# A change to a kernel

A Trainium2 kernel in raw Bass for eight cores. Each change is traced through the code before it is run; then its result is given, and at the end why.

## The inputs

From the reference program:

~~~python
kernel_name = 'mk_seq_preln_d4_jaxref_r8_8fc7a2'
~~~

The reference program's inputs, by name, type and shape, before any split over the cores:

~~~text
L0_attn_x: float32 [4, 512, 128]
L0_attn_g1: float32 [128]
L0_attn_b1: float32 [128]
L0_attn_Wqkv_a: float32 [128, 384]
L0_attn_bqkv_a: float32 [384]
L0_attn_Wp_a: float32 [128, 128]
L0_attn_bp_a: float32 [128]
L0_attn_Wqkv_s: float32 [128, 384]
L0_attn_bqkv_s: float32 [384]
L0_attn_Wo_s: float32 [128, 128]
L0_attn_bo_s: float32 [128]
L0_attn_Wo: float32 [128, 128]
L0_attn_bo: float32 [128]
L0_attn_gm: float32 [128]
L0_attn_bm: float32 [128]
L0_attn_W1: float32 [128, 512]
L0_attn_b1m: float32 [512]
L0_attn_W2: float32 [512, 128]
L0_attn_b2m: float32 [128]
L0_ffn_gate_w: float32 [8, 128]
L0_ffn_experts_gate_up: float32 [8, 352, 128]
L0_ffn_experts_down: float32 [8, 128, 176]
L0_ffn_shared_gate_w: float32 [352, 128]
L0_ffn_shared_up_w: float32 [352, 128]
L0_ffn_shared_down_w: float32 [128, 352]
L0_ffn_shared_expert_gate_w: float32 [1, 128]
L1_attn_ln_g: float32 [128]
L1_attn_ln_b: float32 [128]
L1_attn_qkv_w: float32 [384, 128]
L1_attn_qkv_b: float32 [384]
L1_attn_gate_w: float32 [128, 128]
L1_attn_gate_b: float32 [128]
L1_attn_proj_w: float32 [128, 128]
L1_attn_proj_b: float32 [128]
L1_ffn_gate_w: float32 [16, 128]
L1_ffn_gate_bias: float32 [16]
L1_ffn_Wg: float32 [16, 64, 128]
L1_ffn_Wu: float32 [16, 64, 128]
L1_ffn_Wd: float32 [16, 128, 64]
L1_ffn_Ws_g: float32 [128, 128]
L1_ffn_Ws_u: float32 [128, 128]
L1_ffn_Ws_d: float32 [128, 128]
L2_attn_ln_w: float32 [128]
L2_attn_ln_b: float32 [128]
L2_attn_Wi: float32 [64, 128]
L2_attn_bi: float32 [64]
L2_attn_Wf: float32 [64, 128]
L2_attn_bf: float32 [64]
L2_attn_Wz: float32 [64, 128]
L2_attn_bz: float32 [64]
L2_attn_Wo: float32 [64, 128]
L2_attn_bo: float32 [64]
L2_attn_Wp: float32 [128, 64]
L2_attn_bp: float32 [128]
L2_ffn_W_fc: float32 [512, 128]
L2_ffn_W_proj: float32 [128, 512]
L3_attn_wq: float32 [128, 128]
L3_attn_bq: float32 [128]
L3_attn_wk: float32 [128, 128]
L3_attn_bk: float32 [128]
L3_attn_wv: float32 [128, 128]
L3_attn_bv: float32 [128]
L3_attn_wo: float32 [128, 128]
L3_attn_bo: float32 [128]
L3_ffn_router_w: float32 [128, 8]
L3_ffn_router_b: float32 [8]
L3_ffn_w1: float32 [8, 128, 512]
L3_ffn_b1: float32 [8, 512]
L3_ffn_gate: float32 [8, 512]
L3_ffn_w2: float32 [8, 512, 128]
L3_ffn_b2: float32 [8, 128]
L3_ffn_sw1: float32 [128, 256]
L3_ffn_sb1: float32 [256]
L3_ffn_sgate: float32 [256]
L3_ffn_sw2: float32 [256, 128]
L3_ffn_sb2: float32 [128]
L3_ffn_shared_weight: float32 []
L3_ffn_ln_g: float32 [128]
L3_ffn_ln_b: float32 [128]
~~~

## The kernel

This version passes the check below. Parts that the changes do not touch are left out, as marked.

~~~python
from contextlib import ExitStack
import numpy as np
import concourse.bass as bass
from concourse import mybir
F32 = mybir.dt.float32
BF16 = mybir.dt.bfloat16
ALU = mybir.AluOpType
ACT = mybir.ActivationFunctionType
AX = mybir.AxisListType
P = 128
B, L, D, H = 4, 512, 128, 16
CORES = 8
# ... lines 13 to 28 left out
M_ROW = 96
# ... lines 30 to 39 left out
        self.at, self.parts, self.n = {}, [], 0
# ... lines 41 to 44 left out
        self.at[name] = (self.n, array.shape[1], array.shape[0])
# ... lines 46 to 49 left out
        for (at, n, r), a in zip(self.at.values(), self.parts):
# ... lines 51 to 80 left out
    current = np.where(k <= q, 0.0, NEG)
# ... lines 82 to 138 left out
        a.put(n, g["L2_attn_" + n].T)
    for n in ("bi", "bf", "bz", "bo"):
        a.put(n, g["L2_attn_" + n])
    a.put("Wp", g["L2_attn_Wp"].T)
    a.put("ln_w", g["L2_attn_ln_w"])
    a.put("ln_b", g["L2_attn_ln_b"])
    a.put("W_fc", g["L2_ffn_W_fc"].T)
    a.put("W_proj", g["L2_ffn_W_proj"].T.reshape(4, P, D).transpose(1, 0, 2).reshape(P, 4 * D))
    rows.put("bp", g["L2_attn_bp"][None])
    a = w["L3"]
    a.put("f_wq", g["L3_attn_wq"][:, ho])
    a.put("f_wk", g["L3_attn_wk"][:, ho])
    a.put("f_wv", g["L3_attn_wv"])
    a.put("f_bq", g["L3_attn_bq"][ho])
    a.put("f_bk", g["L3_attn_bk"][ho])
    a.put("wo", g["L3_attn_wo"])
    a.put("router3", g["L3_ffn_router_w"])
    a.put("router3_b", np.broadcast_to(g["L3_ffn_router_b"][None], (P, 8)))
    a.put("gate", np.concatenate([columns(P, g["L3_ffn_gate"].reshape(-1)), columns(P, g["L3_ffn_sgate"])], 1))
    a.put("b1", np.concatenate([columns(P, g["L3_ffn_b1"].reshape(-1)), columns(P, g["L3_ffn_sb1"])], 1))
    a.put("b2", np.concatenate([g["L3_ffn_b2"], g["L3_ffn_sb2"][None]], 0))
    a.put("shared_w", np.broadcast_to(g["L3_ffn_shared_weight"].reshape(1, 1), (P, 1)))
    a.put("ln_g3", np.broadcast_to(g["L3_ffn_ln_g"][None], (P, D)))
    a.put("ln_b3", np.broadcast_to(g["L3_ffn_ln_b"][None], (P, D)))
    rows.put("f_bv", g["L3_attn_bv"][None])
    rows.put("bo3", g["L3_attn_bo"][None])
    rows.put("ones", np.ones((1, P), np.float32))
    def blocks_in(m):
        return m.reshape(P, -1, P)
    def blocks_out(m):
        return m.reshape(-1, P, D).transpose(1, 0, 2).reshape(P, -1)
    def padded(m, n):
        out = np.zeros((m.shape[0], n), m.dtype)
        out[:, :m.shape[1]] = m
        return out
    streams = {}
    n0 = MOE["L0"]["blocks"] * P
    gu = g["L0_ffn_experts_gate_up"]
    gate = padded(np.concatenate([gu[:, :176].reshape(-1, D), g["L0_ffn_shared_gate_w"]], 0).T, n0)
    up = padded(np.concatenate([gu[:, 176:].reshape(-1, D), g["L0_ffn_shared_up_w"]], 0).T, n0)
    down = padded(np.concatenate([g["L0_ffn_experts_down"].transpose(1, 0, 2).reshape(D, -1),
                                  g["L0_ffn_shared_down_w"]], 1), n0)
    streams["L0"] = (np.concatenate([blocks_in(gate), blocks_in(up)], 2).reshape(P, -1), blocks_out(down.T))
    gate = np.concatenate([g["L1_ffn_Wg"].reshape(-1, D), g["L1_ffn_Ws_g"]], 0).T
    up = np.concatenate([g["L1_ffn_Wu"].reshape(-1, D), g["L1_ffn_Ws_u"]], 0).T
    down = np.concatenate([g["L1_ffn_Wd"].transpose(1, 0, 2).reshape(D, -1), g["L1_ffn_Ws_d"]], 1)
    streams["L1"] = (np.concatenate([blocks_in(gate), blocks_in(up)], 2).reshape(P, -1), blocks_out(down.T))
    w1 = np.concatenate([g["L3_ffn_w1"].transpose(1, 0, 2).reshape(D, -1), g["L3_ffn_sw1"]], 1)
    w2 = np.concatenate([g["L3_ffn_w2"].reshape(-1, D), g["L3_ffn_sw2"]], 0)
    streams["L3"] = (w1, blocks_out(w2))
    arrays, at = {}, {}
    for n, wall in w.items():
        arrays["w" + n] = wall.array(P, np.float32)
        at[n] = wall.at
    arrays["rows"] = rows.array(1, np.float32)
    at["rows"] = rows.at
    arrays["cf"], at["cf"], arrays["cb"], at["cb"] = constants()
    arrays["ones_rows"] = bf16_bits(np.ones((3, H * L), np.float32))
    for n, (into, out_of) in streams.items():
        arrays["in" + n], arrays["down" + n] = into, out_of
    for n, hot in expanders().items():
        arrays["hot" + n] = hot
    per_core = []
    for core in range(CORES):
        seq, part = divmod(core, CORES_PER_SEQ)
        own = np.zeros((P, CORES_PER_SEQ), np.float32)
        own[:, part] = 1.0
        tiles = g["L0_attn_x"][seq].reshape(NT, P, D).transpose(1, 0, 2).reshape(P, NT * D)
        per_core.append({"x": np.ascontiguousarray(tiles), "own": own})
    return {k: np.ascontiguousarray(v) for k, v in arrays.items()}, at, per_core
class Link:
    def __init__(self, eng, sem):
        self.eng, self.sem, self.n = eng, sem, 0
    def __call__(self, instruction):
        self.n += 1
        instruction.then_inc(self.sem, 1)
        self.eng.wait_ge(self.sem, self.n)
def program(nc, T, at, shapes):
    with ExitStack() as ctx:
        def sb(name, shape, dt=F32):
# ... lines 219 to 225 stand in the diff
        def S(name):
            if name in ONCE:
                return ONCE[name]
            if name not in phase["sems"]:
                phase["sems"][name] = phase["open"].enter_context(nc.semaphore(name.replace(".", "_")))
            return phase["sems"][name]
        def begin_phase():
            phase["sems"], phase["open"], phase["block"] = {}, ExitStack(), ExitStack()
            return phase["block"].enter_context(nc.Block())
        def end_phase(last=False):
            phase["block"].close()
            if last:
                phase["open"].close()
                return
            numbers = sorted(x.num for x in phase["sems"].values())
            assert numbers == list(range(numbers[0], numbers[0] + len(numbers)))
            nc.all_engine_barrier(sems_to_clear=range(numbers[0], numbers[-1] + 1))
            phase["open"].close()
        PS = ctx.enter_context(nc.psum_tensor("PS", [P, 8, 512], F32))
        X = sb("X", [P, NT, D])
        XO = sb("XO", [P, OWN_TILES, D])
        OWN_IN = sb("OWN_IN", [P, CORES_PER_SEQ])
        A = sb("A", [P, NT, D])
        A2 = sb("A2", [P, NT, D])
        AT = sb("AT", [P, L])
        XS, OUT, QN = A2[:, 0:OWN_TILES, :], A2[:, OWN_TILES:, :], AT[:, 0:OWN]
        NTT = sb("NTT", [P, L])
        T0 = sb("T0", [P, L])
        T1 = sb("T1", [P, L])
        T2 = sb("T2", [P, L])
        T3 = sb("T3", [P, L])
        OT = sb("OT", [P, L])
        QK_A = sb("QK_A", [P, H, 2, L], BF16)
        QK = {"a": QK_A, "f": QK_A}
        QM = sb("QM", [P, NT, 4, P])
        V_A, V_S = (sb("V_" + n, [P, NT, H, VW]) for n in "AS")
        QS, KS = ({a: qk[:, :, i, :] for a, qk in QK.items()} for i in range(2))
        V = {"a": V_A, "s": V_S, "l": V_S, "f": V_A}
        PARTS = sb("PARTS", [P, 6, L], BF16)
        BIG = sb("BIG", [P, GROUPS, L])
        PR = sb("PR", [P, 8, 512])
        SM = PR[:, 4:6, :]
        N_WALL = {n: shapes["w" + n][1] for n in ("L0", "L1", "L2", "L3")}
        WALL = {n: sb("wall_" + n, [P, N_WALL[n]]) for n in ("L0", "L1", "L3")}
        assert N_WALL["L2"] <= N_WALL["L0"]
        WALL["L2"] = WALL["L0"][:, 0:N_WALL["L2"]]
        N_INTO, N_DOWN = ({n: shapes[kind + n][1] for n in MOE} for kind in ("in", "down"))
        EARLY = sb("EARLY", [P, N_INTO["L0"] + N_DOWN["L0"]])
        assert N_DOWN["L3"] <= N_INTO["L0"] + N_DOWN["L0"]
        INTO = {"L0": EARLY[:, 0:N_INTO["L0"]], "L1": sb("into_L1", [P, N_INTO["L1"]]),
                "L3": sb("into_L3", [P, N_INTO["L3"]])}
        DOWN = {"L0": EARLY[:, N_INTO["L0"]:], "L1": sb("down_L1", [P, N_DOWN["L1"]]), "L3": EARLY[:, 0:N_DOWN["L3"]]}
        HOT = {n: sb("hot_" + n, list(shapes["hot" + n]), BF16) for n in MOE}
        CF = sb("CF", [P, shapes["cf"][1]])
        CB = sb("CB", [P, shapes["cb"][1]], BF16)
        ROWS = sb("ROWS", [1, shapes["rows"][1]])
        CT = sb("CT", [51, L], BF16)
        C32 = sb("C32", [9, OWN])
        GM = sb("GM", [P, NT])
        stats = sb("stats", [P, NT, 6])
        moments = sb("moments", [P, NT, 2])
        small = sb("small", [P, 8, NT])
        MASKED = sb("MASKED", [P, 2, 512], BF16)
        MX = sb("MX", [P, 2, 8])
        MXR = sb("MXR", [P, 2, 8])
        MP = sb("MP", [P, 2, 3 * 8], BF16)
        MR = sb("MR", [3 * 8, P], BF16)
        CW = sb("CW", [P, NT, 17])
        CWR = sb("CWR", [P, NT, 17])
        CP = sb("CP", [P, NT * 3 * 17], BF16)
        b1g = sb("b1g", [P, MOE["L3"]["blocks"]])
        vec = sb("vec", [P, 4])
        def all_parts(a):
            if a == "a":
                return BIG[:, :, :].rearrange("p g t -> p (g t)").bitcast(BF16).rearrange("p (n t) -> p n t", t=L)
            return PARTS
        def parts_of(a, which, i):
            return all_parts(a)[:, 3 * which + i, :]
        def words(a, which):
            return QK[a][:, :, :, :].rearrange("p h i t -> p (h i t)").bitcast(F32).rearrange(
                "p (h i t) -> p h i t", h=H, i=2)[:, :, which, :]
# ... lines 307 to 333 left out
        NORMS = {
# ... lines 335 to 341 left out
            "n3": (X, NT, [(A, NTT, None)]),
# ... lines 343 to 346 left out
        TILES_AT, TURNED_AT, RSTD_AT = {}, {}, {}
        for _k, (_src, _nt, _to) in NORMS.items():
            if _k in ("n0", "n2"):
                _tiles = _turned = _rstds = 0
            TILES_AT[_k], TURNED_AT[_k], RSTD_AT[_k] = _tiles, _turned, _rstds
# ... lines 352 to 358 left out
        def vector_norm(v, k, link, before=None):
# ... lines 360 to 376 left out
            for pos, which in enumerate(RSTDS[k]):
                dst = A2 if which == "second" else tok(T1) if k == "n0m" else A
                rstd = 5 if which == "second" else 1
                for hf in range(HALVES):
                    v.wait_ge(S("norm_rstd"), RSTD_AT[k] + len(RSTDS[k]) * hf + pos + 1)
# ... lines 382 to 384 left out
        def gpsimd_norm(g, k):
            nt = NORMS[k][1]
            for hf in range(HALVES):
                ts = slice(nt // HALVES * hf, nt // HALVES * (hf + 1))
                for pos, which in enumerate(RSTDS[k]):
                    var, factor = (0, 1) if which == "first" else (4, 5)
                    g.wait_ge(S("norm_var"), RSTD_AT[k] + len(RSTDS[k]) * hf + pos + 1)
                    g.tensor_tensor(small[:, factor, ts], small[:, var, ts], small[:, 7, ts], ALU.pow
                                    ).then_inc(S("norm_rstd"), 1)
        WARM = {"n0m": 11, "n0f": 9, "n1": 13, "n1f": 10, "n2": 5, "n2f": 12, "n3": 12, "n3f": 6, "a.s1": 8, "f.s1": 24,
# ... lines 395 to 399 left out
        def tensor_norm(pe, k):
            _, nt, results = NORMS[k]
            if k in WARM:
                keep_warm(pe, k, 3 if k == "n3" else 6)
# ... lines 404 to 424 left out
        FROM = {"a": "n0", "s": "n0", "l": "n1", "f": "n3"}
# ... lines 426 to 432 left out
        def tensor_qkv(pe, a):
            lay = LAYER[a]
            if a == "a":
                pe.wait_ge(S("wall_L0_first"), 16)
# ... lines 437 to 490 left out
        def vector_v(v, a, hf):
            v.wait_ge(S(a + ".v"), hf + 1)
            if a in ("a", "s"):
                v.wait_ge(S("v_ready"), 2 if a == "a" else 4)
# ... lines 495 to 565 left out
        def gpsimd_parts(g, chain, step):
# ... lines 567 to 574 left out
            else:
# ... lines 576 to 579 left out
                for j in (first, first + 1):
                    g.tensor_scalar(spread_queries(hf, j), queries(hf), only(j), None, ALU.mult
                                    ).then_inc(S("s.spread"), 1)
        def vector_qk(v, a, link):
# ... lines 584 to 586 left out
            if a == "f":
                wait_norm(v, "n3", 2)
# ... lines 589 to 609 left out
            if a == "l":
                gated(0)
                gated(1)
                for hf in range(HALVES):
                    elu(hf)
                    for j in (2, 3):
                        v.tensor_scalar(spread_queries(hf, j), queries(hf), only(j), None, ALU.mult
                                        ).then_inc(S("l.spread"), 1)
# ... lines 618 to 629 left out
        def stack(eng, a, hf, groups):
            c = half(hf)
            if a == "a" and hf == 0:
                eng.wait_ge(S("zero_a"), 2)
# ... lines 634 to 645 left out
        STEPS, UNITS = 8, 4
        ALL_UNITS = STEPS * UNITS
        PER = {"a": 2, "f": 1}
# ... lines 649 to 716 left out
            act.wait_ge(S(a + ".m_turned"), step + 1)
            if step >= 1:
                act.wait_ge(S(a + ".m_in"), 16 * step)
            r = 3 * HEADS[a]
            act.activation(MR[0:r, :], bank(7).bitcast(BF16)[0:r, 0:P], ACT.Copy).then_inc(S(a + ".m_rows"), 1)
        def sync_max(sp, a):
            for step in range(STEPS):
                t, first = place(a, step)
                sp.wait_ge(S(a + ".m_rows"), step + 1)
                sp.dma_start(QS[a][M_ROW:M_ROW + 3, first:first + HEADS[a], query_tile(a, t)], MR[0:3 * HEADS[a], :]
                             ).then_inc(S(a + ".m_in"), 16)
        def score_2(pe, a, n):
            step, u = divmod(n, UNITS)
            t, first = place(a, step)
            b = 3 + n % 2
            if u == 0:
                pe.wait_ge(S(a + ".m_in"), 16 * (step + 1))
            if n >= 2:
                pe.wait_ge(S(a + ".exp"), n - 1)
            if a == "a":
                pe.matmul(bank(b), cb("ident"), cb("mask_k0" if t == 0 else "mask_k"), start=True, stop=True,
                          skip_group_check=True)
                for j in range(2):
                    h = first + 2 * u + j
                    for c in range(1 if t == 0 else 0, 2):
                        last = pe.matmul(PS[:, b, 256 * j + 128 * c:256 * j + 128 * (c + 1)],
                                         KS[a][:, h, tile(t - 1 + c)], QS[a][:, h, tile(t)],
                                         start=False, stop=True, skip_group_check=True)
            else:
                for j in range(4):
                    last = pe.matmul(PS[:, b, tile(j)], KS[a][:, first + j, tile(u)],
                                     QS[a][:, first + j, query_tile(a, t)],
                                     start=True, stop=True, skip_group_check=True)
            last.then_inc(S(a + ".s2"), 1)
        def exp_2(act, a, n):
            act.wait_ge(S(a + ".s2"), n + 1)
            if n >= 8:
                act.wait_ge(S(a + ".pv"), (n - 8) // PER[a] + 1)
            act.activation(PR[:, n % 8, :], bank(3 + n % 2), ACT.Exp, scale=SCALE).then_inc(S(a + ".exp"), 1)
        def values(pe, a, i):
            o, k = divmod(i, 4)
            pe.wait_ge(S(a + ".exp"), (i + 1) * PER[a])
            if i == 0:
                pe.wait_ge(S(a + ".v_in"), HALVES)
            if k == 0 and o >= 2:
                pe.wait_ge(S(a + ".out"), o - 1)
            if a == "a":
                for c in range(1 if o == 0 else 0, 2):
                    for j in range(4):
                        u = 2 * i + j // 2
                        last = pe.matmul(PS[32 * j:32 * j + 32, 5 + o % 2, tile(k)], V[a][:, o - 1 + c, 4 * k + j, :],
                                         PR[:, u % 8, 256 * (j % 2) + 128 * c:256 * (j % 2) + 128 * (c + 1)],
                                         start=(c == 1 if o == 0 else c == 0), stop=(c == 1),
                                         tile_position=(0, 32 * j))
            else:
                for j in range(4):
                    last = pe.matmul(PS[32 * j:32 * j + 32, 5 + o % 2, 0:P], V[a][:, k, place(a, o)[1] + j, :],
                                     PR[:, i % 8, tile(j)], start=(k == 0), stop=(k == NT - 1),
                                     tile_position=(0, 32 * j))
            last.then_inc(S(a + ".pv"), 1)
        def copy_out(act, a, o):
            act.wait_ge(S(a + ".pv"), 4 * (o + 1))
            if o == 0:
                for hf in range(HALVES):
                    wait_stacked(act, a, hf)
            if a == "a":
                i = act.activation(BIG[:, :, tile(o)], bank(5 + o % 2).rearrange("p (g q) -> p g q", g=GROUPS), ACT.Copy)
            else:
                t, first = place(a, o)
                i = act.activation(BIG[:, first // 4, tile(t)], PS[:, 5 + o % 2, 0:P], ACT.Copy)
            i.then_inc(S(a + ".out"), 1)
        def steps(a):
            for s in range(-LEAD[a], ALL_UNITS):
                one = s + LEAD[a]
                turn = one // UNITS - 1 if one % UNITS == TURN[a] and one >= UNITS and one // UNITS <= STEPS else None
                yield s, (one if one < ALL_UNITS else None), turn
        def tensor_softmax(pe, a):
            pe.wait_ge(S("cb_in"), 16)
            pe.wait_ge(S("ones_in"), 16)
            pe.wait_ge(S(a + ".p0"), both(a, 1))
# ... lines 797 to 803 stand in the diff
                if a == "a" and s == 0:
                    pe.wait_ge(S("s.v_in"), HALVES)
                if one == (ALL_UNITS // HALVES if a == "a" else 0):
                    wait_stacked(pe, a, 1)
                if s < 0:
                    keep_warm(pe, "lead", 3)
                if one is not None:
                    score_1(pe, a, one)
                if turn is not None:
                    turn_max(pe, a, turn)
                if s >= 0:
                    score_2(pe, a, s)
                    if s % PER[a] == PER[a] - 1 and s >= PER[a]:
                        values(pe, a, s // PER[a] - 1)
                if s == 3 * ALL_UNITS // 4 + 1:
                    tensor_gather(pe, a, 0)
                if s == ALL_UNITS - 3 and a == "a":
                    tensor_gather(pe, a, 1)
            values(pe, a, ALL_UNITS // PER[a] - 1)
            if a == "f":
                tensor_gather(pe, a, 1)
        def scalar_softmax(act, a):
            every = 4 * PER[a]
            for s, _, turn in steps(a):
                if turn is not None:
                    copy_max(act, a, turn)
                if s >= 0:
                    exp_2(act, a, s)
                    if s % every == PER[a] + 1 and s >= every:
                        copy_out(act, a, s // every - 1)
            copy_out(act, a, ALL_UNITS // every - 1)
        def vector_softmax(v, a, link):
            for n in range(ALL_UNITS):
                max_1(v, a, n)
            for step in range(2):
                vector_gather(v, a, step, link)
        PRODUCTS = (0, 1, 7, 5)
        K_TURNED = (4, 6)
        def wait_spread(pe, a, hf):
            if a == "s":
                pe.wait_ge(S("s.spread"), 4 * (hf + 1))
            else:
                pe.wait_ge(S("l.spread"), 2 * (hf + 1))
                pe.wait_ge(S("l.spread_too"), 2 * (hf + 1))
            pe.wait_ge(S(a + ".f"), both(a, hf))
        def tensor_turn_k(pe, a, hf):
            pe.wait_ge(S(a + ".f"), both(a, hf))
            if hf == 0:
                pe.wait_ge(S(a + ".v_in"), 1)
            elif a == "s":
                pe.wait_ge(S("a.sum"), HALVES)
            for t in range(TPH):
                last = pe.transpose(PS[:, K_TURNED[hf], tile(t)], T1[:, tile(TPH * hf + t)], cf("ident"))
            last.then_inc(S(a + ".k_turned"), 1)
        def tensor_linear_products(pe, a, i):
            n, g = divmod(i, GROUPS)
            rows = slice(32 * g, 32 * (g + 1))
            if g == 0 and n % TPH == 0:
                wait_spread(pe, a, n // TPH)
            if i >= 4:
                pe.wait_ge(S(a + ".masked"), i - 3)
            if i == 2 and a == "s":
                pe.wait_ge(S("a.sum"), HALVES)
            if i == 3:
                pe.wait_ge(S(a + ".v_in"), HALVES)
            pe.matmul(bank(PRODUCTS[i % 4]), T1[rows, tile(n)], QM[rows, n, :, :].rearrange("p j q -> p (j q)"),
                      start=True, stop=True, tile_position=(32 * g, 0)).then_inc(S(a + ".s"), 1)
        def tensor_linear_start(pe, a):
            if a == "l":
                pe.wait_ge(S("l.z"), 1)
                keep_warm(pe, "l.turn", 0)
            tensor_turn_k(pe, a, 0)
            if a == "s":
                pe.wait_ge(S("a.ot"), 1)
            tensor_linear_products(pe, a, 0)
            tensor_linear_products(pe, a, 1)
        def tensor_linear(pe, a):
            def through(n, g):
                i = GROUPS * n + g
                o = 2 + n % 2
# ... lines 884 to 895 left out
                last.then_inc(S(a + ".pv"), 1)
# ... lines 897 to 924 left out
        def vector_linear(v, a, link):
            mask = cf("causal").unsqueeze(1).to_broadcast([P, 4, P])
            for n in range(NT):
                for g in range(GROUPS):
                    i = GROUPS * n + g
                    v.wait_ge(S(a + ".s"), i + 1)
                    if i >= 4:
                        v.wait_ge(S(a + ".pv"), i - 3)
# ... lines 933 to 937 left out
                if n < NT - 1:
                    v.wait_ge(S(a + ".state"), n + 1)
                    if n >= 1:
                        v.wait_ge(S(a + ".pv"), GROUPS * n)
# ... lines 942 to 948 left out
        def scalar_linear(act, a):
            for n in range(NT):
                act.wait_ge(S(a + ".pv"), GROUPS * (n + 1))
# ... lines 952 to 969 left out
        def tensor_gather(pe, a, step):
# ... lines 971 to 979 left out
            elif step == 0:
                pe.wait_ge(S(a + ".max"), ALL_UNITS)
            elif step == 1 and a == "a":
                pe.wait_ge(S("a.m_rows"), STEPS)
            else:
                pe.wait_ge(S(a + ".exp"), ALL_UNITS)
# ... lines 986 to 1346 left out
                link(v.tensor_reduce(r1, sc, AX.X, ALU.add))
                link(v.reciprocal(r1, r1))
                link(v.tensor_tensor(sc, sc, by_row(r1), ALU.mult))
                if m == "L0":
                    v.wait_ge(S("L0.sw"), 1)
                    v.tensor_scalar(small[:, 6, :], small[:, 6, :], 1.0, None, ALU.add)
                top_of(v, link, sc, 8, 2, sel, nt)
                if m == "L0":
                    v.tensor_tensor(CW[:, :, 0:8], sel, sc, ALU.mult)
                    link(v.reciprocal(CW[:, :, 8], small[:, 6, :]))
                else:
                    link(v.tensor_tensor(sel, sel, sc, ALU.mult))
                    link(v.tensor_reduce(r1, sel, AX.X, ALU.add))
                    link(v.reciprocal(r1, r1))
                    link(v.tensor_tensor(CW[:, 0:nt, 0:8], sel, by_row(r1), ALU.mult))
                    v.wait_ge(S("L3.sw"), 1)
                    link(v.tensor_copy(CW[:, 0:nt, 8], vec[:, 0:1].to_broadcast([P, nt])))
            cp = parts_by_tile(m).rearrange("p t (a e) -> p t a e", a=3)
            cw, left = CW[:, 0:nt, 0:E1], CWR[:, 0:nt, 0:E1]
            link(v.tensor_copy(cp[:, :, 0, :], cw))
            link(v.tensor_tensor(left, cw, cp[:, :, 0, :], ALU.subtract))
            link(v.tensor_copy(cp[:, :, 1, :], left))
            v.tensor_tensor(cp[:, :, 2, :], left, cp[:, :, 1, :], ALU.subtract).then_inc(S(m + ".cp"), 1)
        def scalar_route(act, m):
            lg, sc, _, tmp = route_views(m)
            act.wait_ge(S(m + ".lg"), 1)
            act.activation(sc, tmp, ACT.Sigmoid if m == "L1" else ACT.Exp).then_inc(S(m + ".sg"), 1)
            if m == "L0":
                act.activation(small[:, 6, :], lg[:, :, 8], ACT.Exp, scale=-1.0).then_inc(S("L0.sw"), 1)
        def SPIKES(n):
            return PR[:, 6 + n % 2, :].bitcast(BF16)[:, HALF * (n // 2 % 2):HALF * (n // 2 % 2 + 1)]
        N = 64
        LOG_IN, LOG_KEEP, IN_GATE, KEEP_GATE = (t[0:N, :] for t in (T0, T1, T2, T3))
        STABLE = big[0:N, 0:L + 1]
        Z_IN, Z_OUT = big[0:N, 2 * L:3 * L], big[0:N, 3 * L:4 * L]
        CELL, CELL_TANH = T0[0:N, :], T1[0:N, :]
        WALL_FIRST = at["L0"]["first"][0]
        CF_FIRST = at["cf"]["causal"][0]
        block = begin_phase()
        @block.sync
        def _(sp):
            sp.dma_start(flat(X), T["x"]).then_inc(S("x_in"), 16)
            sp.dma_start(WALL["L0"][:, 0:WALL_FIRST], T["wL0"][:, 0:WALL_FIRST]).then_inc(S("wall_L0_first"), 16)
            sp.dma_start(CB[:, :], T["cb"]).then_inc(S("cb_in"), 16)
            sp.dma_start(CF[:, CF_FIRST:], T["cf"][:, CF_FIRST:]).then_inc(S("cf_in"), 16)
            sp.dma_start(WALL["L0"][:, WALL_FIRST:], T["wL0"][:, WALL_FIRST:]).then_inc(S("wall_L0"), 16)
            sp.wait_ge(S("zero_a"), 2)
            sp.dma_start(KS["a"][M_ROW:M_ROW + 3, :, :], T["ones_rows"].rearrange("p (h t) -> p h t", h=H)
                         ).then_inc(S("ones_in"), 16)
            for hf in range(HALVES):
                stack(sp, "a", hf, BY_SYNC)
            sync_max(sp, "a")
        @block.gpsimd
        def _(g):
            chain = Link(g, S("gpsimd_chain"))
            def bring_first(m):
                g.dma_start(INTO[m][:, :], T["in" + m]).then_inc(S("experts_" + m), 16)
                g.dma_start(HOT[m][:, :], T["hot" + m]).then_inc(S("experts_" + m), 16)
            def bring_down(m):
                g.dma_start(DOWN[m][:, :], T["down" + m]).then_inc(S("experts_" + m), 16)
            def bring_wall(m):
                g.dma_start(WALL[m][:, :], T["w" + m]).then_inc(S("wall_" + m), 16)
            g.memset(small[:, 7, :], -0.5).then_inc(S("half_ready"), 1)
            g.memset(words("a", 0), 0.0).then_inc(S("zero_a"), 1)
            g.wait_ge(S("half_ready"), 1)
            def set_values(values_in, n):
                g.memset(values_in[:, :, :, :], 0.0).then_inc(S("v_ready"), 1)
                g.wait_ge(S("v_ready"), n + 1)
                g.memset(values_in[:, :, :, E], 1.0).then_inc(S("v_ready"), 1)
            gpsimd_norm(g, "n0")
            set_values(V_A, 0)
            for hf in range(HALVES):
                stack(g, "a", hf, BY_GPSIMD)
            set_values(V_S, 2)
            gpsimd_max(g, "a", chain)
            g.wait_ge(S("a.m_in"), 16 * STEPS)
            bring_first("L0")
            bring_down("L0")
            bring_wall("L1")
            bring_first("L1")
# ... lines 1427 to 1432 stand in the diff
            gpsimd_norm(g, "n1")
            g.wait_ge(S("L0.logits"), 1)
            bring_wall("L2")
            g.wait_ge(S("L0.down"), MOE["L0"]["blocks"])
            bring_down("L3")
            gpsimd_norm(g, "n1f")
            gpsimd_experts(g, "L1")
            g.wait_ge(S("n1f_first"), NT)
            g.tensor_tensor(flat(X), flat(X), flat(A), ALU.add).then_inc(S("x_plus_norm"), 1)
        @block.scalar
        def _(act):
            link = Link(act, S("scalar_chain"))
            act.dma_start(CF[:, 0:CF_FIRST], T["cf"][:, 0:CF_FIRST]).then_inc(S("ident_in"), 16)
            act.dma_start(ROWS[:, :], T["rows"]).then_inc(S("rows_in"), 16)
            act.dma_start(OWN_IN[:, :], T["own"]).then_inc(S("own_in"), 16)
            act.wait_ge(S("half_ready"), 1)
            act.wait_ge(S("wall_L0_first"), 16)
            scalar_norm(act, "n0")
            scalar_qk(act, "a")
            act.wait_ge(S("wall_L0"), 16)
            scalar_qk(act, "s")
            scalar_softmax(act, "a")
            for hf in range(HALVES):
                act.wait_ge(S("a.proj"), hf + 1)
                act.activation(flat(A2)[:, half(hf)], hbank(6 + hf), ACT.Identity, bias=w("L0", "bp_a")
                               ).then_inc(S("a.sum"), 1)
            scalar_linear(act, "s")
            scalar_ready(link, ACT.Gelu)
            scalar_norm(act, "n0m")
            for n in range(8):
                hf, m = divmod(n, 4)
                act.wait_ge(S("mlp.up"), n + 1)
                act.activation(BIG[:, m, half(hf)], hbank(m), ACT.Gelu, bias=w("L0", "b1m", m, m + 1)
                               ).then_inc(S("mlp.gelu"), 1)
            scalar_ready(link, ACT.Exp)
            scalar_norm(act, "n0f")
            scalar_route(act, "L0")
            scalar_experts(act, "L0")
            act.wait_ge(S("wall_L1"), 16)
            scalar_ready(link, ACT.Sigmoid)
            scalar_norm(act, "n1")
            scalar_qk(act, "l")
            scalar_linear(act, "l")
            scalar_ready(link, ACT.Sigmoid)
            scalar_norm(act, "n1f")
            scalar_route(act, "L1")
            scalar_experts(act, "L1")
        @block.vector
        def _(v):
            link = Link(v, S("vector_chain"))
            v.memset(words("a", 1), 0.0).then_inc(S("zero_a"), 1)
            v.wait_ge(S("x_in"), 16)
            vector_norm(v, "n0", link)
            vector_qk(v, "a", link)
            v.wait_ge(S("wall_L0"), 16)
            vector_qk(v, "s", link)
            v.wait_ge(S("cb_in"), 16)
            vector_softmax(v, "a", link)
            vector_k_turned(v, "s", 0)
            vector_gather(v, "a", 2, link)
            v.wait_ge(S("cf_in"), 16)
            vector_linear(v, "s", link)
            for hf in range(HALVES):
                v.wait_ge(S("a.sum"), hf + 1)
                v.wait_ge(S("s.proj"), hf + 1)
                v.scalar_tensor_tensor(out=flat(A2)[:, half(hf)], in0=hbank((1, 7)[hf]), scalar=w("L0", "bo_s"),
                                       in1=flat(A2)[:, half(hf)], op0=ALU.add, op1=ALU.add
                                       ).then_inc(S("s.sum"), 1)
            vector_norm(v, "n0m", link, lambda hf: vector_back(v, "mixed", tok(T0), A, link, hf))
            link(v.tensor_tensor(flat(X), flat(X), T0[:, :], ALU.add))
            vector_norm(v, "n0f", link, lambda hf: vector_back(v, "mlp.back", X, X, link, hf))
            vector_route(v, "L0", link)
            vector_experts(v, "L0")
            v.wait_ge(S("wall_L1"), 16)
            vector_norm(v, "n1", link, lambda hf: vector_add_experts(v, "L0", link, hf))
            vector_qk(v, "l", link)
            vector_k_turned(v, "l", 0)
            vector_linear(v, "l", link)
            vector_norm(v, "n1f", link, lambda hf: vector_back(v, "l.back", X, X, link, hf))
            vector_route(v, "L1", link)
            vector_experts(v, "L1")
            for hf in range(HALVES):
                vector_add_experts(v, "L1", link, hf)
        @block.tensor
        def _(pe):
            pe.wait_ge(S("ident_in"), 16)
            tensor_norm(pe, "n0")
            tensor_qkv(pe, "a")
            tensor_qkv(pe, "s")
            pe.wait_ge(S("cf_in"), 16)
            tensor_softmax(pe, "a")
            tensor_linear_start(pe, "s")
            tensor_gather(pe, "a", 2)
            for hf in range(HALVES):
                wait_ot(pe, "a", hf)
                pe.matmul(hbank(6 + hf), w("L0", "Wp_a"), OT[:, half(hf)], start=True, stop=True
                          ).then_inc(S("a.proj"), 1)
            tensor_linear(pe, "s")
            for hf in range(HALVES):
                if hf:
                    keep_warm(pe, "s.ot", 0)
                wait_ot(pe, "s", hf)
                pe.matmul(hbank((1, 7)[hf]), w("L0", "Wo_s"), OT[:, half(hf)], start=True, stop=True
                          ).then_inc(S("s.proj"), 1)
            tensor_back(pe, "mixed", "bo", lambda k, t: flat(A2)[:, tile(t)], lambda k: w("L0", "Wo"),
                        ready=lambda hf: pe.wait_ge(S("s.sum"), hf + 1))
            tensor_norm(pe, "n0m")
            for n in range(8):
                hf, m = divmod(n, 4)
                if n < 2:
                    wait_norm(pe, "n0m", n + 1)
                if n >= 4:
                    pe.wait_ge(S("mlp.gelu"), n - 3)
                pe.matmul(hbank(m), w("L0", "W1", P * m, P * (m + 1)), T2[:, half(hf)],
                          start=True, stop=True).then_inc(S("mlp.up"), 1)
            tensor_back(pe, "mlp.back", "b2m", lambda k, t: BIG[:, k, tile(t)],
                        lambda k: w("L0", "W2", P * k, P * (k + 1)), depth=4,
                        ready=lambda hf: pe.wait_ge(S("mlp.gelu"), 4 * (hf + 1)))
            tensor_norm(pe, "n0f")
            tensor_experts(pe, "L0")
            tensor_norm(pe, "n1")
            tensor_qkv(pe, "l")
            tensor_linear_start(pe, "l")
            tensor_linear(pe, "l")
            tensor_back(pe, "l.back", "proj_b", lambda k, t: OT[:, tile(t)], lambda k: w("L1", "proj_w"),
                        ready=lambda hf: (hf and keep_warm(pe, "l.ot", 0), wait_ot(pe, "l", hf)), late=(1,))
            tensor_norm(pe, "n1f")
            tensor_experts(pe, "L1")
        end_phase()
        block = begin_phase()
        @block.sync
        def _(sp):
            for hf in range(HALVES):
                stack(sp, "f", hf, BY_SYNC)
            sync_max(sp, "f")
            for t in range(OWN_TILES):
                sp.wait_ge(S("x_final"), t + 1)
                sp.dma_start(T["out"][:, tile(t)], OUT[:, t, :]).then_inc(S("out_done"), 16)
            sp.wait_ge(S("out_done"), 16 * OWN_TILES)
        @block.gpsimd
        def _(g):
# ... lines 1574 to 1582 stand in the diff
                n = HALVES * step + 1
                g.wait_ge(S("spk.step"), n + 1)
                if step >= 2:
                    g.wait_ge(S("spk.counted"), n - 3)
                g.tensor_scalar(SPIKES(n), (T0, T1)[step % 2][:, half(1)], -1.0, None, ALU.is_lt
                                ).then_inc(S("spk.spiked_too"), 1)
            gpsimd_norm(g, "n3")
            for hf in range(HALVES):
                stack(g, "f", hf, BY_GPSIMD)
            gpsimd_max(g, "f", chain)
            g.wait_ge(S("x_spiked"), HALVES)
            g.wait_ge(S("own_in"), 16)
            g.tensor_scalar(flat(XO), flat(X)[:, half(0)], OWN_IN[:, 0:1], None, ALU.mult).then_inc(S("own_parts"), 1)
            g.tensor_scalar(XS.rearrange("p t d -> p (t d)"), flat(X)[:, half(1)], OWN_IN[:, 1:2], None, ALU.mult).then_inc(S("own_parts"), 1)
            g.wait_ge(S("own_parts"), 2)
            g.tensor_tensor(flat(XO), flat(XO), XS.rearrange("p t d -> p (t d)"), ALU.add).then_inc(S("own_x"), 1)
            gpsimd_norm(g, "n3f")
            for t in range(OWN_TILES):
                g.wait_ge(S("y_moments"), t + 1)
                chain(g.tensor_scalar(small[:, 0, t:t + 1], moments[:, t, 1:2], EPS, None, ALU.add))
                g.tensor_tensor(small[:, 1, t:t + 1], small[:, 0, t:t + 1], small[:, 7, t:t + 1], ALU.pow
                                ).then_inc(S("y_rstd"), 1)
        @block.scalar
        def _(act):
            link = Link(act, S("scalar_chain"))
            act.wait_ge(S("wall_L2"), 16)
            scalar_ready(link, ACT.Sigmoid)
            scalar_norm(act, "n2")
            act.wait_ge(S("wall_L3"), 16)
            act.activation(vec[:, 0:1], w("L3", "shared_w"), ACT.Sigmoid).then_inc(S("L3.sw"), 1)
            act.wait_ge(S("g.proj"), 4)
            act.activation(Z_OUT, PS[0:N, 3, :], ACT.Sigmoid, bias=w("L2", "bo")).then_inc(S("g.z"), 1)
            act.activation(Z_IN, PS[0:N, 2, :], ACT.Tanh, bias=w("L2", "bz")).then_inc(S("g.z"), 1)
            for i in range(2):
                act.wait_ge(S("g.arg"), i + 1)
                act.activation((IN_GATE, KEEP_GATE)[i], (IN_GATE, KEEP_GATE)[i], ACT.Exp).then_inc(S("g.exp"), 1)
            act.wait_ge(S("g.c"), 1)
            for hf in range(HALVES):
                act.activation(CELL_TANH[:, half(hf)], CELL[:, half(hf)], ACT.Tanh).then_inc(S("g.tanh"), 1)
            scalar_norm(act, "n2f")
            for n in range(8):
                act.wait_ge(S("spk.up"), n + 1)
                if n >= 4:
                    act.wait_ge(S("spk.h"), n - 3)
                act.activation(PR[:, n % 4, 0:HALF], hbank(n % 4), ACT.Relu).then_inc(S("spk.relu"), 1)
            for step in range(SPIKE_STEPS):
                n = HALVES * step
                sign = PR[:, 4 + step % 2, 0:HALF]
                act.wait_ge(S("spk.step"), n + 1)
                if step >= 2:
                    act.wait_ge(S("spk.spiked"), step - 1)
                act.activation(sign, (T0, T1)[step % 2][:, half(0)], ACT.Sign, scale=-0.5,
                               bias=small[:, 7, 0:1]).then_inc(S("spk.sign"), 1)
                act.wait_ge(S("spk.sign"), step + 1)
                if step >= 2:
                    act.wait_ge(S("spk.counted"), n - 3)
                act.activation(SPIKES(n), sign, ACT.Relu).then_inc(S("spk.spiked"), 1)
            act.wait_ge(S("wall_L3"), 16)
            scalar_norm(act, "n3")
            scalar_qk(act, "f")
            scalar_softmax(act, "f")
            scalar_ready(link, ACT.Exp)
            scalar_norm(act, "n3f")
            scalar_route(act, "L3")
            scalar_experts_3(act)
        @block.vector
        def _(v):
            link = Link(v, S("vector_chain"))
            v.wait_ge(S("wall_L2"), 16)
            vector_norm(v, "n2", link)
            v.wait_ge(S("g.proj"), 2)
            v.tensor_scalar(LOG_IN, PS[0:N, 0, :], w("L2", "bi"), 20.0, ALU.add, ALU.min).then_inc(S("g.log"), 1)
            v.tensor_scalar(LOG_KEEP, PS[0:N, 1, :], w("L2", "bf"), 20.0, ALU.add, ALU.min).then_inc(S("g.log"), 1)
            v.wait_ge(S("g.log"), 1)
            v.tensor_scalar(LOG_IN, LOG_IN, -20.0, None, ALU.max).then_inc(S("g.log"), 1)
            v.wait_ge(S("g.log"), 2)
            link(v.tensor_scalar(LOG_KEEP, LOG_KEEP, -20.0, None, ALU.max))
            v.wait_ge(S("g.log"), 3)
            link(v.memset(STABLE[:, 0:1], 0.0))
            link(v.tensor_tensor_scan(STABLE[:, 1:L + 1], LOG_KEEP, LOG_IN, 0.0, ALU.add, ALU.max))
# ... lines 1663 to 1706 left out
            vector_norm(v, "n3", link, spikes)
# ... lines 1708 to 1717 left out
        def _(pe):
# ... lines 1719 to 1742 left out
            tensor_norm(pe, "n3")
# ... lines 1744 to 1754 left out
    arrays, at, per_core = lay_out(inputs)
# ... lines 1756 to 1764 left out
~~~

## The check

Each version is built for the chip and then run in the instruction-level simulator with its race detector on. The run must end, and the outputs must be finite and agree with the reference within bounds. A version can fail by a data race, a semaphore race, a deadlock, NaN or inf, wrong values, a read of memory that it has not written, or a refusal by the build. The simulator fills memory that was never written with NaN and refuses most reads of bytes that still belong to an earlier tile.

## Change 1, to the kernel above

~~~diff
--- before.py
+++ after.py
@@ -219,7 +219,7 @@
             return ctx.enter_context(nc.sbuf_tensor(name, shape, dt))
         ONCE = {n: ctx.enter_context(nc.semaphore(n)) for n in
                 ["x_in", "own_in", "ident_in", "cf_in", "cb_in", "rows_in", "ones_in", "half_ready",
-                 "v_ready", "zero_a", "wall_L0_first", "out_done"]
+                 "v_ready", "zero_a", "m_zero", "wall_L0_first", "out_done"]
                 + ["wall_" + n for n in ("L0", "L1", "L2", "L3")]
                 + ["experts_" + n for n in MOE]}
         phase = {}
@@ -797,7 +797,7 @@
             keep_warm(pe, a + ".s1", 7)
             wait_stacked(pe, a, 0)
             if a == "f":
-                pe.wait_ge(S("f.m_zero"), 1)
+                pe.wait_ge(S("m_zero"), 1)
             if a == "a":
                 pe.wait_ge(S("s.relu"), both("s", 1))
             for s, one, turn in steps(a):
@@ -1427,6 +1427,10 @@
             bring_down("L1")
             bring_wall("L3")
             bring_first("L3")
+            g.wait_ge(S("a.pv"), ALL_UNITS // PER["a"])
+            g.wait_ge(S("s.spread"), 8)
+            g.memset(words("a", 0)[M_ROW:, :, :], 0.0).then_inc(S("m_zero"), 1)
+            g.wait_ge(S("m_zero"), 1)
             gpsimd_norm(g, "n0m")
             gpsimd_norm(g, "n0f")
             gpsimd_experts(g, "L0")
@@ -1574,9 +1578,6 @@
             chain = Link(g, S("gpsimd_chain"))
             gpsimd_norm(g, "n2")
             gpsimd_norm(g, "n2f")
-            g.wait_ge(S("norm_rstd"), RSTD_AT["n3"])
-            g.memset(words("a", 0)[M_ROW:, :, :], 0.0).then_inc(S("f.m_zero"), 1)
-            g.wait_ge(S("f.m_zero"), 1)
             g.wait_ge(S("wall_L3"), 16)
             g.tensor_tensor(b1g[:, :], w("L3", "b1"), w("L3", "gate"), ALU.mult).then_inc(S("L3.b1g"), 1)
             for step in range(SPIKE_STEPS):
~~~

### Trace

1. The hunks in order.
 - `ONCE` gains `"m_zero"`, one kernel-long semaphore.
 - `tensor_softmax` for "f" waits on `m_zero` instead of `f.m_zero`.
 - The phase 1 GpSimd block gains waits on `a.pv` and `s.spread`, the memset of `words("a", 0)[M_ROW:, :, :]` (partitions 96 to 127 of the Q half of `QK_A`), and a wait on `m_zero`.
 - The phase 2 GpSimd block loses a wait on `norm_rstd`, the same memset and its wait.

2. Semaphore allocation. `S(name)` returns `ONCE[name]` first, so `m_zero` never enters `phase["sems"]`. Before the change `ONCE` held 12 + 4 + 3 = 19 names; now it holds 20. The phase semaphores start one number later and stay consecutive, so the assert in `end_phase` sees the same kind of range. `sems_to_clear` covers only the phase range, so `m_zero` keeps 1 across the barrier. The full phase 1 count cannot be formed from the printed lines; growth is one.

3. Can the `a.pv` wait be met? The threshold is 32 // 2 = 16. `values` adds one per call. In the loop, s = 3 gives `values(0)`, s = 17 gives `values(7)`, s = 31 gives `values(14)`, and the call after the loop gives `values(15)`. The total is exactly 16. PE needs exp, `m_in`, `a.v_in`, and the gathers to get there. GpSimd's stacking, `set_values` and `gpsimd_max` precede the new wait, and `gpsimd_norm(g, "n0m")` after it serves work that PE reaches only after the softmax. No cycle forms.

4. Can `s.spread` reach 8? `wait_spread` asks `4 * (hf + 1)`, so 8 at hf = 1, in code that passes. The printed increments are `g.tensor_scalar(spread_queries(hf, j), ...)` in `gpsimd_parts`, whose call sites are left out. The block shows no later GpSimd call that could issue them except norms and experts, and PE needs them in `tensor_linear(pe, "s")`, before n0m. They therefore precede the new wait or come from another engine. It closes.

5. Does the memset race with layer "a" uses of the Q rows? `score_2` n = 31 reads `QS["a"]`; its `s2` increment leads to exp 32, which `values(15)` waits for through `(i + 1) * PER[a]` = 32. PE matmuls complete in program order per the Trainium skill (TensorE: Matmul & The Clock Gate), so every earlier `score_1` read is finished as well. The DMA writes of `sync_max` are covered by `g.wait_ge(S("a.m_in"), 16 * STEPS)` = 128, the full total of eight DMAs. Stacking writes are ordered through `wait_stacked` on PE, ahead of `a.pv`. The ones DMA targets `KS`, index 1 of the i axis, while `words("a", 0)` takes index 0: disjoint bytes. The initial zeroing was waited on via `zero_a`. No race here.

6. Does anything dirty partitions 96 to 127 of Q between the new memset and `score_1` of "f"? `QK` maps only "a" and "f" to `QK_A`; `words("a", 1)` is used in the opening memset only. The printed uses for s, l, both MoEs, the gates and spikes name `T0`..`T3`, `QM`, `BIG`, `PR`. The `KS` ones rows at 96 to 98 are written once (`ones_in`) and must survive the same interval for "f", interleaved per head with Q rows; a scratch view over those partitions would break them. The expert and `keep_warm` bodies are left out, so no line there can be quoted.

7. Phase 2 order. PE waits `m_zero` 1, set in phase 1 and followed by GpSimd's own wait, then the all-engine barrier. `sync_max` for "f" writes rows 96 to 98 only after `f.m_rows`, which descends from PE's `score_1`. The stacked rows are written after the barrier, hence after the memset. No printed line still waits on `f.m_zero`.

8. Does the removed `norm_rstd` wait protect a neighbour? The next GpSimd instruction reads the L3 wall and writes `b1g`; the n2f norm touches `small`. No bytes are shared. `gpsimd_norm("n3")` waits on `norm_var` from Vector, whose n2f work consumed the earlier rstd. Closed.

9. Operand legality. The memset is SBUF, GpSimd, F32, partition start 96, 32 partitions, identical to the removed expression. In phase 1 the following norm touches `small` only, after the `m_zero` wait.

10. Weighing. No fault is found. The riskiest access is the early memset against layer "a" reads and row DMAs; `g.wait_ge(S("a.pv"), ALL_UNITS // PER["a"])` with the `a.m_in` wait closes it. The remaining doubt is an unseen scratch use of those partitions. The forecast is that the version passes.

Verdict before the run: it passes the check (chance of passing: 88 in 100).

### Result

The version passed the check. It also gave the right result on a Trainium2 chip.

## Why change 1 passed

A near version failed with a data race:

~~~text
RaceCondition: Serialization hazard (Pool instruction with Q7 core 6 writing SBUF partitions 96-111 then Pool instruction with Q7 core 0 writing SBUF partitions 96-111): the earlier instruction is Pool instruction #97 and engine Pool is only synchronized with Pool instructions through #93 when the current instruction issues; two Q7 cores both reading, or both writing, the same 16 SBUF partitions at the same time can corrupt data and hang the Pool engine (seen on trn2 hardware). Make the Pool engine wait for the earlier instruction's completion before it issues the current one.
Earlier instruction:
[cut]
~~~

From that version to this one:

~~~diff
--- before.py
+++ after.py
@@ -1428,4 +1428,8 @@
             bring_wall("L3")
             bring_first("L3")
+            g.wait_ge(S("a.pv"), ALL_UNITS // PER["a"])
+            g.wait_ge(S("s.spread"), 8)
+            g.memset(words("a", 0)[M_ROW:, :, :], 0.0).then_inc(S("m_zero"), 1)
+            g.wait_ge(S("m_zero"), 1)
             gpsimd_norm(g, "n0m")
             gpsimd_norm(g, "n0f")
@@ -1434,6 +1438,4 @@
             g.wait_ge(S("L0.logits"), 1)
             bring_wall("L2")
-            g.wait_ge(S("a.pv"), ALL_UNITS // PER["a"])
-            g.memset(words("a", 0)[M_ROW:, :, :], 0.0).then_inc(S("m_zero"), 1)
             g.wait_ge(S("L0.down"), MOE["L0"]["blocks"])
             bring_down("L3")
~~~

The deciding rule comes from the message: two Q7 cores may not both write the same 16 partitions unless Pool waits for the earlier instruction. The Q7 cores of a Pool compute instruction are counted from the start partition of its operand. The memset of `words("a", 0)[M_ROW:, :, :]` starts at partition 96, so its core 0 writes 96-111. An operand that starts at 0 has core 6 there, even at other bytes.

In this version `g.wait_ge(S("s.spread"), 8)` covers the query spreads, including those GpSimd issues. The `a.m_in` and `a.pv` waits cover the maximum work, and the `V_S` memsets are covered through `s.v_in`, which PE waits for inside `tensor_softmax`, at s = 0, before the first `values` call. Afterwards `g.wait_ge(S("m_zero"), 1)` holds the next Pool writes, those of `gpsimd_norm(g, "n0m")`.

The near version put the memset after `gpsimd_norm(g, "n1")`. Its `L0.logits` and `a.pv` waits belong to earlier work. The message says Pool was synchronized only through #93 when #97 conflicted. #97 is likely one of the n1 power writes or expert work; the message is cut and does not name it. It also had no wait on `m_zero` right after the memset.

In the passing kernel the phase 2 memset had `g.wait_ge(S("norm_rstd"), RSTD_AT["n3"])` before it and `g.wait_ge(S("f.m_zero"), 1)` after it.

The trace in hindsight. The forecast was right. Recounted: 19 names become 20, `a.pv` ends at 16, and `values(15)` waits for 32.

Steps 5 and 7 order the bytes correctly, but the trace never tests which Q7 core serves partition 96, the risk in the near version. Step 9 quotes the `m_zero` wait without saying why Pool needs it. Step 8 compares bytes only; the removed pair also guarded Pool against itself, and went with its memset.

Step 4 rested on left-out call sites, and step 6 on left-out bodies; the pass settles the doubt in step 6 for this run, and the chip run gave the right result.

To carry over. When a Pool compute instruction whose operand starts at a partition other than 0 is moved, check that a wait or an explicit drain on Pool itself covers earlier Pool compute instructions in which another Q7 core likewise reads, or likewise writes, those partitions, and this instruction before the next such one, even where the bytes differ.
